# A change to a kernel

A Trainium2 kernel in raw Bass. Each change is traced through the code before it is run; then its result is given, and at the end why.

## The inputs

The reference program's inputs, by name, type and shape:

~~~text
x: float32 [6250, 128]
src: int32 [200000]
dst: int32 [200000]
L0_gnn_w: float32 [256, 128]
L0_gnn_a: float32 [128, 1]
L1_gnn_W: float32 [128, 128]
L1_gnn_A_left: float32 [4, 32, 1]
L1_gnn_A_right: float32 [4, 32, 1]
L1_gnn_residual_projection: float32 [128, 128]
~~~

## The kernel

This version passes the check below. Parts that the changes do not touch are left out, as marked.

~~~python
from contextlib import ExitStack
import concourse.bass as bass
from concourse import mybir
F32 = mybir.dt.float32
BF16 = mybir.dt.bfloat16
I32 = mybir.dt.int32
U32 = mybir.dt.uint32
ALU = mybir.AluOpType
ACT = mybir.ActivationFunctionType
AX = mybir.AxisListType
RMAX = bass.bass_isa.ReduceOp.max
P = 128
C = 128
HEADS = 4
# ... lines 15 to 26 left out
class Stage(ExitStack):
# ... lines 28 to 30 left out
    def semaphore(self, name):
# ... lines 32 to 56 left out
PAIRS = 25
SCORE_COLS = 32
GX = 7
LOADS_1, AHEAD_1 = 3, 5
LANES = 2
# ... lines 62 to 75 left out
        to = to.rearrange("p (a n l) -> p a n l", n=2, l=P)[:, :, 0, :]
# ... lines 77 to 79 left out
def bin_windows(nc, k, PQ, rows, wide_rows, src_rows, X, x, src, dst, e0):
    NB, RING, E = NBK, 3, dst.shape[0]
    LANE_G, BLK_G, SUB_B, SUB_T, SPREADS = 8, 7, 7, 6, 4
    HALF, LATE = W_T // 2, 8
    EARLY = W_T - LATE
    SAME, FIRST, SECOND = 37 * W_T, FIRST_WINDOWS, 4
    F32R = mybir.dt.float32r
    with Stage(nc) as ctx:
        def sb(name, shape, dt=F32):
            return ctx.enter_context(nc.sbuf_tensor(f"bin_{name}", shape, dt))
        def ps(name, shape, dt=F32):
            return ctx.enter_context(nc.psum_tensor(f"bin_{name}", shape, dt))
        s = {n: ctx.semaphore("bin_" + n) for n in (
            "keyed", "chain", "spread", "key_spread", "onehot", "same", "base", "base_summed", "picked", "ranked",
            "rank_summed", "rank_spread", "away", "lanes", "late_lanes", "payload", "slots", "raw", "turned", "bytes", "x_turned",
            "x_in_sbuf", "const", "product", "high", "rest", "low")}
# ... lines 96 to 107 left out
        far, minus_one, negated = sb("away_from_rank", [P, LATE, P], BF16), sb("minus_one", [P, 1]), sb("negated", [P, P], F32R)
# ... lines 109 to 125 left out
        with nc.Block() as block:
# ... lines 127 to 152 left out
            def _(dve):
# ... lines 154 to 214 left out
                nc.vector.memset(minus_one[:], -1.0)
                nc.vector.tensor_scalar(negated[:], k.ident[:], -1.0, None, ALU.mult).then_inc(s["const"], 1)
# ... lines 217 to 238 left out
            def _(pe):
# ... lines 240 to 246 left out
                def rank(n):
# ... lines 248 to 259 left out
                    halves = eq.rearrange("p (h x) -> p h x", h=2)
                    for t in range(0, 9, 3):
                        nc.tensor.matmul(counts[:, 0:3, :].rearrange("p j (h c) -> p h j c", h=2)[:, :, :, 9:18], k.ident_b[:],
                                         halves[:, :, t * W_T:(t + 3) * W_T].rearrange("p h (i t) -> p h i t", t=W_T)[:, :, :, 9:18],
# ... lines 264 to 302 left out
                def take_off(n):
                    if n == 0:
                        pe.wait_ge(s["const"], 1)
# ... lines 306 to 323 left out
            def _(act):
                def spread_key(n):
# ... lines 326 to 331 left out
                    for a in range(3):
                        ins = nc.scalar.copy(wide[:, n % SPREADS, a], k.placed[:, a, n, :].unsqueeze(2).to_broadcast([P, W_T, BLK_G]))
# ... lines 334 to 336 left out
                    nc.scalar.copy(key_b, k.key[:, n, :].unsqueeze(2).to_broadcast([P, W_T, HALF])).then_inc(s["key_spread"], 1)
                def take_base(n):
# ... lines 339 to 341 left out
                    nc.scalar.copy(base_sum[:], base_ps).then_inc(s["base_summed"], 1)
                def measure_ranks(n):
                    if n >= 1:
                        act.wait_ge(s["late_lanes"], n)
                    for t in range(LATE):
                        ins = nc.scalar.activation(far[:, t, :], k.iota_b[:], ACT.Abs, scale=-1.0,
                                                   bias=rank_sum[:, n % 2, EARLY + t:EARLY + t + 1])
                    ins.then_inc(s["away"], 1)
                def place_late(n):
# ... lines 351 to 353 left out
                    nc.scalar.activation(lanes[:, EARLY:W_T], far[:], ACT.Relu, scale=-1.0, bias=k.one_col[:]).then_inc(s["late_lanes"], 1)
                def spread_rank(n):
# ... lines 356 to 358 left out
                    nc.scalar.copy(rank_b[:, 0:EARLY], rank_sum[:, n % 2, 0:EARLY].unsqueeze(2).to_broadcast([P, EARLY, LANE_G])
                                   ).then_inc(s["rank_spread"], 1)
                def take_raw(n):
# ... lines 362 to 364 left out
                    if n == 0:
                        act.wait_ge(s["const"], 1)
                    nc.scalar.activation(k.SL[:, :, n, 0:NB], slots_ps.rearrange("p (a b) -> p a b", a=2), ACT.Identity, bias=minus_one[:])
                    nc.scalar.copy(raw[:, n % 2, :], slots_ps).then_inc(s["raw"], 1)
                def take_bytes(n):
# ... lines 370 to 372 left out
                    nc.scalar.copy(as_rows[0:2 * NB, n % 2, :], turned)
                    nc.scalar.copy(as_bytes[0:2 * NB, n % 2, :], turned).then_inc(s["bytes"], 1)
                def take_x(n):
# ... lines 376 to 378 left out
                    nc.scalar.copy(xt[:, n % 2, :], xps).then_inc(s["x_in_sbuf"], 1)
                def take_high(n):
                    act.wait_ge(s["product"], n + 1)
                    nc.scalar.copy(PQ[:, n, 0, :], prod[:, n % 2, 0:2 * C]).then_inc(s["high"], 1)
                def take_low(n):
                    act.wait_ge(s["rest"], n + 1)
                    nc.scalar.copy(PQ[:, n, 1, :], prod[:, n % 2, 0:2 * C]).then_inc(s["low"], 1)
# ... lines 386 to 410 left out
def score_edges(nc, k, PQ, rows, lane_rows, X, e0, den_out, flag, edges):
    NB, PER = NBK, 13
    R = PAIRS * PER
    HOTS, EARLY, RING = 3, 3, 4
# ... lines 415 to 422 left out
    with Stage(nc) as ctx:
        def sb(name, shape, dt=F32):
            return ctx.enter_context(nc.sbuf_tensor(f"sc_{name}", shape, dt))
        def ps(name, shape, dt=F32):
            return ctx.enter_context(nc.psum_tensor(f"sc_{name}", shape, dt))
        s = {n: ctx.semaphore("sc_" + n) for n in (
            "const", "chain", "hot", "away", "late_hot", "z", "positive", "leaky", "dotted", "kept", "turned", "exp", "part_high", "part_rest", "part_middle", "parts", "staged", "lane_hot", "added", "opened",
# ... lines 430 to 444 left out
        halves = (slice(0, PAIRS), slice(PAIRS, NB))
# ... lines 446 to 497 left out
        with nc.Block() as block:
# ... lines 499 to 514 left out
            def _(dve):
# ... lines 516 to 544 left out
                def lane_hot(pair, i):
                    group = lane_group(pair, i)
                    o, b0 = den_items(pair)[i]
                    if o == 0 and group >= LANES:
                        dve.wait_ge(s["added"], items_through(group - LANES))
                        dve.wait_ge(k.lanes_stored[group % LANES], 16 * (group // LANES))
# ... lines 551 to 556 left out
                nc.vector.memset(den_out[:, NB:], 1.0).then_inc(s["const"], 1)
                def has_edge(h):
                    rows = halves[h].stop - halves[h].start
                    return ohs[:].rearrange("p h i o l -> p (h i o l)")[:, 0:rows * NB].rearrange("p (a b) -> p a b", b=NB)
                def find_edges(h):
                    if h >= 1:
                        dve.wait_ge(s["counted"], h)
                    ch.link(nc.vector.tensor_scalar(has_edge(h), k.SLs[:, halves[h], 0:NB], 0.0, None, ALU.is_ge))
# ... lines 565 to 597 left out
            def _(pe):
# ... lines 599 to 646 left out
                pe.wait_ge(s["const"], 1)
# ... lines 648 to 666 left out
            def _(act):
                def make(r):
# ... lines 669 to 673 left out
                    nc.scalar.activation(away[:, :, 0:nw, :], bytes_of(r)[:, EARLY, :, 0:nw, :], ACT.Abs,
                                         bias=k.part_neg[:, 0:1]).then_inc(s["away"], 1)
# ... lines 676 to 678 left out
                    nc.scalar.activation(hot[:, r % HOTS, EARLY, :, 0:nw, :], away[:, :, 0:nw, :], ACT.Relu,
                                         bias=k.one_col[:, 0:1], scale=-1.0).then_inc(s["late_hot"], 1)
# ... lines 681 to 689 left out
                def keep(pair):
# ... lines 691 to 693 left out
                    nc.scalar.copy(dots[:], dps[:, pair % 2, :]).then_inc(s["kept"], 1)
# ... lines 695 to 706 left out
                def take_high(pair):
# ... lines 708 to 711 left out
                    nc.scalar.copy(ep[:, pair % 2, 0:nw, :, 0], e0[:, n0:n0 + nw, 0:NB]).then_inc(s["part_high"], 1)
                def take_middle(pair):
                    nw = 2 if pair < PAIRS - 1 else 1
                    act.wait_ge(s["part_rest"], pair + 1)
                    nc.scalar.copy(ep[:, pair % 2, 0:nw, :, 1], rest_of(pair)).then_inc(s["part_middle"], 1)
                def stage(pair):
# ... lines 718 to 720 left out
                    nc.scalar.copy(lane_pairs[:, pair % 2, 0:nw], k.SL[:, 0, 2 * pair:2 * pair + nw, 0:NB].unsqueeze(3)
                                   .to_broadcast([P, nw, NB, 2])).then_inc(s["staged"], 1)
                def store_lanes(pair, g):
                    group, nw = pair * 7 + g, (2 if pair < PAIRS - 1 else 1)
                    act.wait_ge(s["lane_hot"], items_through(group))
                    act.dma_start(lane_rows[GX * g:GX * g + GX, :, 2 * pair:2 * pair + nw, :].rearrange("b p n l -> p b n l"),
                                  ohs[:, group % LANES, :, 0:nw, :]).then_inc(k.lanes_stored[group % LANES], 16)
                act.wait_ge(s["const"], 1)
# ... lines 729 to 751 left out
def layer0_sums(nc, k, parts, xs, den, src_rows, e0, X, S, mean_var):
    NB, PER = NBK, NBK // GX
    R = NB * PER
    RING, LOADS, SPLIT = 3, 4, 4
    BY_SCALAR = (2, 4, 6)
    F32R = mybir.dt.float32r
    with Stage(nc) as ctx:
        def sb(name, shape, dt=F32):
            return ctx.enter_context(nc.sbuf_tensor(f"l0_{name}", shape, dt))
        def ps(name, shape, dt=F32):
            return ctx.enter_context(nc.psum_tensor(f"l0_{name}", shape, dt))
        s = {n: ctx.semaphore("l0_" + n) for n in (
            "chain", "scaled", "scaled_late", "part_high", "part_rest", "part_middle", "part_low",
            "hot", "staged", "lane", "lane_wide", "gathered", "messages", "late_messages", "high", "low", "added", "taken", "summed", "stats")}
        loaded = [ctx.semaphore(f"l0_loaded{h}") for h in range(LOADS)]
        rden = sb("rden", [P, k.NI])
        got = sb("got", [P, LOADS, GX * P], BF16)
        hot = sb("src_onehot", [P, RING, GX, P], BF16)
        lane, lane_wide = sb("lane", [P, 2, GX, P], BF16), sb("lane_wide", [P, 2, GX, P], F32R)
        lane_pairs = sb("lane_pairs", [P, 2, NB, 2], BF16)
        msg, halves = sb("messages", [P, 2, GX, C]), sb("message_halves", [P, 2, SPLIT, 2, C], F32R)
        stats = sb("stats", [P, 2, 6])
        gps = ps("gathered", [P, 2, 1024])
        acc = ps("acc", [P, 2, 512])
        def chunk(c):
            return slice(c * GX, (c + 1) * GX)
        def wait_scaled(eng, c):
            late = len([i for i in BY_SCALAR if i <= c])
            if c in BY_SCALAR:
                eng.wait_ge(s["scaled_late"], late)
            else:
                eng.wait_ge(s["scaled"], c + 1 - late)
        with nc.Block() as block:
            @block.sync
            def _(sp):
                for u in range(R):
                    n, g = divmod(u, PER)
                    if u >= LOADS:
# ... lines 790 to 795 stand in the diff
                def scale(c):
                    nc.vector.tensor_tensor(xs[:, chunk(c), :], X[:, chunk(c), :],
                                            rden[:, chunk(c)].unsqueeze(2).to_broadcast([P, GX, C]), ALU.mult).then_inc(s["scaled"], 1)
                def part_rest(c):
                    wait_scaled(dve, c)
                    dve.wait_ge(s["part_high"], c + 1)
                    nc.vector.tensor_tensor(xs[:, chunk(c), :], xs[:, chunk(c), :], parts[:, chunk(c), 0, :], ALU.subtract
                                            ).then_inc(s["part_rest"], 1)
                def part_low(c):
                    dve.wait_ge(s["part_middle"], c + 1)
                    nc.vector.tensor_tensor(parts[:, chunk(c), 2, :], xs[:, chunk(c), :], parts[:, chunk(c), 1, :], ALU.subtract
                                            ).then_inc(s["part_low"], 1)
                def make(u):
                    dve.wait_ge(loaded[u % LOADS], 16 * (u // LOADS + 1))
                    if u >= RING:
                        dve.wait_ge(s["gathered"], u - RING + 1)
                    nc.vector.tensor_scalar(hot[:, u % RING].rearrange("p i l -> p (i l)"), got[:, u % LOADS], k.part1[:, 0:1],
                                            None, ALU.is_equal).then_inc(s["hot"], 1)
                def weigh(t):
                    n, g = divmod(t, PER)
                    dve.wait_ge(s["gathered"], t + 1)
                    if t >= 2:
                        dve.wait_ge(s["low"], t - 1)
                    nc.vector.tensor_tensor(msg[:, t % 2, 0:SPLIT], gps[:, t % 2, 0:SPLIT * P].rearrange("p (i c) -> p i c", i=SPLIT),
                                            e0[:, n, g * GX:g * GX + SPLIT].unsqueeze(2).to_broadcast([P, SPLIT, C]), ALU.mult
                                            ).then_inc(s["messages"], 1)
                def take_low(t):
                    dve.wait_ge(s["high"], t + 1)
                    nc.vector.tensor_tensor(halves[:, t % 2, :, 1, :], msg[:, t % 2, 0:SPLIT], halves[:, t % 2, :, 0, :], ALU.subtract
                                            ).then_inc(s["low"], 1)
                def take(n):
                    dve.wait_ge(s["added"], (n + 1) * PER)
                    nc.vector.tensor_reduce(S[:, n, :], acc[:, n % 2, 0:2 * C].rearrange("p (q c) -> p c q", q=2), AX.X, ALU.add
                                            ).then_inc(s["taken"], 1)
                def measure(n):
                    dve.wait_ge(s["summed"], n + 1)
# ... lines 832 to 873 left out
            def _(pool):
                for n in range(NB):
                    pool.wait_ge(s["taken"], n + 1)
                    nc.gpsimd.tensor_tensor(X[:, n, :], X[:, n, :], S[:, n, :], ALU.add).then_inc(s["summed"], 1)
            @block.tensor
            def _(pe):
# ... lines 880 to 892 left out
                def add_up(t):
# ... lines 894 to 896 left out
                    if g == 0 and n >= 2:
                        pe.wait_ge(s["taken"], n - 1)
                    for i in range(SPLIT, GX):
                        nc.tensor.matmul(acc[:, n % 2, 0:C], lane_wide[:, t % 2, i, :].bitcast(F32), msg[:, t % 2, i, :],
                                         start=(g == 0 and i == SPLIT), stop=False, skip_group_check=True)
                    pe.wait_ge(s["low"], t + 1)
                    for i in range(SPLIT):
                        last = g == PER - 1 and i == SPLIT - 1
                        ins = nc.tensor.matmul(acc[:, n % 2, 0:2 * C], lane_wide[:, t % 2, i, :],
                                               halves[:, t % 2, i].rearrange("p h c -> p (h c)"), start=False, stop=last,
# ... lines 907 to 914 left out
            def _(act):
# ... lines 916 to 919 left out
                def part_high(c):
                    wait_scaled(act, c)
                    nc.scalar.copy(parts[:, chunk(c), 0, :], xs[:, chunk(c), :]).then_inc(s["part_high"], 1)
                def part_middle(c):
                    act.wait_ge(s["part_rest"], c + 1)
                    nc.scalar.copy(parts[:, chunk(c), 1, :], xs[:, chunk(c), :]).then_inc(s["part_middle"], 1)
                def widen(t):
                    act.wait_ge(s["lane"], t + 1)
                    if t >= 2:
                        act.wait_ge(s["added"], t - 1)
                    nc.scalar.copy(lane_wide[:, t % 2], lane[:, t % 2]).then_inc(s["lane_wide"], 1)
                def weigh_late(t):
# ... lines 932 to 935 left out
                    for i in range(SPLIT, GX):
# ... lines 937 to 940 left out
                def take_high(t):
                    act.wait_ge(s["messages"], t + 1)
                    nc.scalar.copy(halves[:, t % 2, :, 0, :], msg[:, t % 2, 0:SPLIT]).then_inc(s["high"], 1)
                def stage(n):
                    if n >= 2:
                        act.wait_ge(s["lane"], (n - 1) * PER)
                    nc.scalar.copy(lane_pairs[:, n % 2], k.SL[:, 1, n, 0:NB].unsqueeze(2).to_broadcast([P, NB, 2])
# ... lines 948 to 956 left out
                widen(0)
                for t in range(R):
# ... lines 959 to 967 left out
                    if t + 1 < R:
                        widen(t + 1)
# ... lines 970 to 982 left out
    to, arrives, _ = place_of_rows(k, got, S, u)
    sp.dma_start(to.rearrange("p a x -> p (a x)"),
                 wide_rows[g, 2 * b:2 * b + 2].rearrange("a i l -> (a i l)").partition_broadcast(P)).then_inc(arrives, 16)
def norm_and_project(nc, k, X, mean_var, hp, R, got, S, wide_rows):
    NB, PER = NBK, 3
    HW, W = C + 2 * HEADS, 2 * C + 2 * HEADS
    G = -(-NB // PER)
    with Stage(nc) as ctx:
        def sb(name, shape, dt=F32):
            return ctx.enter_context(nc.sbuf_tensor(f"np_{name}", shape, dt))
# ... lines 993 to 1005 left out
        with nc.Block() as block:
# ... lines 1007 to 1065 left out
            def _(act):
                def take_turned(g):
# ... lines 1068 to 1070 left out
                    nc.scalar.copy(xt[:, g % 2, 0:count(g), :], tps[:, g % 2, 0:count(g) * C].rearrange("p (i c) -> p i c", c=C)
                                   ).then_inc(s["turned_in_sbuf"], 1)
                def take_high(g):
                    act.wait_ge(s["product"], g + 1)
                    nc.scalar.copy(hp[:, blocks(g), 0, :], product(g)).then_inc(s["high"], 1)
                def keep(g):
                    nc.scalar.copy(R[:, blocks(g), :], rps[:, g % 2, 0:count(g) * C].rearrange("p (i c) -> p i c", c=C)
                                   ).then_inc(s["kept"], 1)
                def take_middle(g):
                    act.wait_ge(s["rest"], g + 1)
                    nc.scalar.copy(hp[:, blocks(g), 1, :], rest[:, g % 2, 0:count(g), :]).then_inc(s["middle"], 1)
                act.wait_ge(s["chain"], 1)
                nc.scalar.activation(dev[:], dev[:], ACT.Sqrt).then_inc(s["deviation"], 1)
                take_turned(0)
                for g in range(G):
                    if g + 1 < G:
                        take_turned(g + 1)
                    take_high(g)
                    keep(g)
                    take_middle(g)
def layer1(nc, k, hp, got, wide_rows, lane_rows, spare, X, S, den4):
    NB, PER, AHEAD, LOADS = NBK, NBK // GX, 10, 4
    R = NB * PER
    RING = AHEAD + 1
    CW, HP, FIRST = C + HEADS, 3 * HEADS, 28
    SPLIT, F32R = 6, mybir.dt.float32r
    with Stage(nc) as ctx:
        def sb(name, shape, dt=F32):
            return ctx.enter_context(nc.sbuf_tensor(f"l1_{name}", shape, dt))
        def ps(name, shape, dt=F32):
            return ctx.enter_context(nc.psum_tensor(f"l1_{name}", shape, dt))
        s = {n: ctx.semaphore("l1_" + n) for n in (
            "chain", "const", "hot", "scored", "absent", "first_read", "last_read", "first_lifted", "last_lifted", "top", "all", "negated", "exp", "lane_wide", "gathered",
            "messages", "last_message", "weights", "high", "low", "added", "taken", "summed")}
        hot = sb("onehot", [P, RING + 2, GX, P], BF16)
        src_hot, dst_hot = hot[:, 0:2], hot[:, 2:]
        arrived = [ctx.semaphore(f"l1_lanes_arrived{h}") for h in range(LOADS)]
        absent, never, exp_ready = sb("absent", [P, 2, NB], BF16), sb("never", [P, P], BF16), sb("exp_ready", [P, 1])
# ... lines 1109 to 1115 stand in the diff
        acc = ps("acc", [P, 2, 512])
        with nc.Block() as block:
            @block.sync
            def _(sp):
                def load_lanes(t):
                    b, g = divmod(t, PER)
                    if t >= LOADS:
                        sp.wait_ge(s["lane_wide"], t - LOADS + 1)
                    sp.dma_start(lane[:, t % LOADS], lane_rows[b, :, GX * g:GX * g + GX, :]).then_inc(arrived[t % LOADS], 16)
                for u in range(LOADS_1 + AHEAD_1, R):
                    turn = (u - LOADS_1 - AHEAD_1) // LOADS_1
# ... lines 1127 to 1134 stand in the diff
                        load_lanes(u - AHEAD - 2 + LOADS - 1)
                for t in range(R - AHEAD - 2 + LOADS - 1, R):
                    load_lanes(t)
            @block.vector
            def _(dve):
                ch = Chain(dve, s["chain"])
                def make(u):
                    rows, arrived, count = place_of_rows(k, got, S, u)
                    dve.wait_ge(arrived, count)
                    if u >= RING:
                        dve.wait_ge(s["gathered"], u - RING + 1)
                    if u >= 2:
                        dve.wait_ge(s["scored"], u - 1)
                    at, to = u % 2, 2 + u % RING
                    nc.vector.tensor_scalar(hot[:, at:to + 1:to - at].rearrange("p a i l -> p a (i l)"), rows,
                                            k.part1[:, 0:1], None, ALU.is_equal).then_inc(s["hot"], 1)
                def take_scores(b, bank, i, j):
                    nc.vector.tensor_reduce(
                        parts[:, i:j, :], sps[:, bank, 0:(j - i) * HP].rearrange("p (i q e) -> p i e q", q=3, e=HEADS),
                        AX.X, ALU.add).then_inc(s["last_read" if bank else "first_read"], 1)
                def lift(b, bank, i, j):
                    dve.wait_ge(s["last_read" if bank else "first_read"], b + 1)
                    if b >= 2:
                        dve.wait_ge(s["exp"], b - 1)
                    flat = parts[:, i:j, :].rearrange("p i e -> p (i e)")
                    nc.vector.scalar_tensor_tensor(out=score[:, b % 2, i:j, :].rearrange("p i e -> p (i e)"), in0=flat, scalar=ALPHA,
                                                   in1=flat, op0=ALU.mult, op1=ALU.max
# ... lines 1162 to 1166 left out
                    take_scores(b, 0, 0, FIRST)
                def take_last(b):
                    dve.wait_ge(s["scored"], (b + 1) * PER)
                    if b >= 1:
                        dve.wait_ge(s["last_lifted"], b)
                    take_scores(b, 1, FIRST, NB)
                def find_top(b):
                    dve.wait_ge(s["first_lifted"], b + 1)
                    dve.wait_ge(s["last_lifted"], b + 1)
                    if b >= 2:
                        dve.wait_ge(s["all"], b - 1)
                    nc.vector.tensor_reduce(top[:, b % 2:b % 2 + 1], score[:, b % 2].rearrange("p i e -> p (i e)"), AX.X, ALU.max
                                            ).then_inc(s["top"], 1)
                def weigh(t):
                    b, g = divmod(t, PER)
                    dve.wait_ge(s["gathered"], t + 1)
                    if g == 0:
                        dve.wait_ge(s["exp"], b + 1)
                    if t >= 2:
                        dve.wait_ge(s["low"], t - 1)
                    w = GX - 1
                    nc.vector.tensor_tensor(
                        msg[:, t % 2, 0:w, 0:C].rearrange("p i (e d) -> p i e d", e=HEADS),
                        gps[:, t % 2, 0:w * P].rearrange("p (i e d) -> p i e d", i=w, e=HEADS),
                        weight[:, b % 2, g * GX:g * GX + w, :].unsqueeze(3).to_broadcast([P, w, HEADS, D]), ALU.mult
                    ).then_inc(s["messages"], 1)
                def take_low(t):
# ... lines 1194 to 1202 stand in the diff
                        make(t + AHEAD)
                    if (t + 2) % PER == 0 and 0 <= (t + 2) // PER < NB:
                        take_last((t + 2) // PER)
                        lift((t + 2) // PER, 1, FIRST, NB)
                        find_top((t + 2) // PER)
                    if 0 <= t < R:
                        weigh(t)
                    if (t + 4) % PER == 0 and 0 <= (t + 4) // PER < NB:
# ... lines 1211 to 1232 stand in the diff
                        pool.wait_ge(s["added"], t - 1)
                    pool.wait_ge(s["hot"], min(t + AHEAD, R - 1) + 1)
                    nc.gpsimd.tensor_copy(lane_wide[:, t % 2], lane[:, t % LOADS]).then_inc(s["lane_wide"], 1)
                pool.wait_ge(s["const"], 2)
# ... lines 1237 to 1249 stand in the diff
                    nc.tensor.matmul(sps[:, bank, 0:(j - i) * HP].rearrange("p (i c) -> p i c", c=HP)[:, :, 0:HEADS], never[:],
                                     absent[:, b % 2, i:j].unsqueeze(2).to_broadcast([P, j - i, HEADS]), start=True, stop=False,
                                     skip_group_check=True)
                def add_scores(u):
                    b, g = divmod(u, PER)
                    if g == 0:
                        pe.wait_ge(s["absent"], b + 1)
                        if b >= 1:
                            pe.wait_ge(s["first_read"], b)
                        exclude(b, 0, 0, FIRST)
                    if g == FIRST // GX:
                        if b >= 1:
                            pe.wait_ge(s["last_read"], b)
                        exclude(b, 1, FIRST, NB)
                    pe.wait_ge(s["hot"], u + 1)
                    for i in range(GX):
                        n = g * GX + i
                        bank, at = (0, n) if n < FIRST else (1, n - FIRST)
                        o = sps[:, bank, at * HP:(at + 1) * HP]
                        nc.tensor.matmul(o, dst_hot[:, u % RING, i, :], hp[:, n, :, C + HEADS:C + 2 * HEADS], start=False, stop=False,
                                         skip_group_check=True)
                        ins = nc.tensor.matmul(o, src_hot[:, u % 2, i, :], hp[:, b, :, C:C + HEADS], start=False,
                                               stop=(n in (FIRST - 1, NB - 1)), skip_group_check=True)
                    ins.then_inc(s["scored"], 1)
                def gather(t):
                    b, g = divmod(t, PER)
                    if t >= 2:
                        pe.wait_ge(s["messages"], t - 1)
                        pe.wait_ge(s["last_message"], t - 1)
                    for i in range(GX):
                        for q in range(3):
                            ins = nc.tensor.matmul(gps[:, t % 2, i * P:(i + 1) * P], dst_hot[:, t % RING, i, :],
                                                   hp[:, g * GX + i, q, 0:C], start=(q == 0), stop=(q == 2))
                    ins.then_inc(s["gathered"], 1)
                def add_up(t):
                    b, g = divmod(t, PER)
                    pe.wait_ge(s["messages"], t + 1)
# ... lines 1287 to 1293 stand in the diff
                        nc.tensor.matmul(acc[:, b % 2, 0:CW], lane_wide[:, t % 2, i, :].bitcast(F32), msg[:, t % 2, i, :],
                                         start=(g == 0 and i == SPLIT), stop=False, skip_group_check=True)
                    pe.wait_ge(s["low"], t + 1)
                    for i in range(SPLIT):
                        last = g == PER - 1 and i == SPLIT - 1
                        ins = nc.tensor.matmul(acc[:, b % 2, 0:2 * CW], lane_wide[:, t % 2, i, :],
                                               halves[:, t % 2, i].rearrange("p h c -> p (h c)"), start=False, stop=last,
                                               skip_group_check=True)
                    ins.then_inc(s["added"], 1)
                pe.wait_ge(s["const"], 1)
                for t in range(-AHEAD, R):
                    if t + AHEAD < R:
                        add_scores(t + AHEAD)
                    if 0 <= t + 2 < R:
                        gather(t + 2)
                    if t >= 0:
                        add_up(t)
            @block.scalar
            def _(act):
                def find_absent(b):
                    if b >= 2:
                        act.wait_ge(s["scored"], (b - 1) * PER)
                    nc.scalar.activation(absent[:, b % 2], k.SL[:, 0, 0:NB, b], ACT.Relu, scale=-1.0).then_inc(s["absent"], 1)
                def exponent(b):
                    act.wait_ge(s["all"], b + 1)
                    if b >= 2:
                        act.wait_ge(s["exp"], b - 1)
                    nc.scalar.activation(neg[:, b % 2:b % 2 + 1], k.m_all[:, b:b + 1], ACT.Copy, scale=-1.0).then_inc(s["negated"], 1)
                    act.wait_ge(s["negated"], b + 1)
                    if b >= 2:
                        act.wait_ge(s["messages"], (b - 1) * PER)
                        act.wait_ge(s["last_message"], (b - 1) * PER)
                        act.wait_ge(s["weights"], (b - 1) * PER)
                    nc.scalar.activation(weight[:, b % 2], score[:, b % 2], ACT.Exp, bias=neg[:, b % 2:b % 2 + 1]
                                         ).then_inc(s["exp"], 1)
                def copy_weights(t):
                    b, g = divmod(t, PER)
                    if g == 0:
                        act.wait_ge(s["exp"], b + 1)
                    if t >= 2:
                        act.wait_ge(s["added"], t - 1)
                        act.wait_ge(s["low"], t - 1)
                    nc.scalar.copy(msg[:, t % 2, :, C:CW], weight[:, b % 2, g * GX:(g + 1) * GX, :]).then_inc(s["weights"], 1)
                def take_high(t):
                    act.wait_ge(s["messages"], t + 1)
                    act.wait_ge(s["weights"], t + 1)
                    if t >= 2:
                        act.wait_ge(s["added"], t - 1)
                    nc.scalar.copy(halves[:, t % 2, :, 0, :], msg[:, t % 2, 0:SPLIT, :]).then_inc(s["high"], 1)
                def weigh_last(t):
                    b, g = divmod(t, PER)
                    i, n = GX - 1, g * GX + GX - 1
                    for e in range(HEADS):
                        ins = nc.scalar.activation(msg[:, t % 2, i, e * D:(e + 1) * D], gps[:, t % 2, i * P + e * D:i * P + (e + 1) * D],
                                                   ACT.Copy, scale=weight[:, b % 2, n, e:e + 1])
# ... lines 1349 to 1359 stand in the diff
                for t in range(-4, R + 4):
                    if (t + 1) % PER == 0 and 0 <= (t + 1) // PER < NB:
                        exponent((t + 1) // PER)
                    if 0 <= t < R:
                        copy_weights(t)
                        take_high(t)
                        weigh_last(t)
                    if t >= 0 and (t - 2) % PER == 0 and (t - 2) // PER + 2 < NB:
# ... lines 1368 to 1373 stand in the diff
    def __init__(self, nc, k, ctx, tag, src, dst):
        self.tag = tag
        self.T = src.shape[0] // EP
        self.ITERS = self.T // (2 * G)
        assert self.ITERS * 2 * G == self.T
        self.NP = k.NI * P
        def sb(name, shape, dt=F32):
            return ctx.enter_context(nc.sbuf_tensor(f"{tag}_{name}", shape, dt))
        self.src, self.dst = sb("src", [P, self.T], I32), sb("dst", [P, self.T], I32)
        self.below = sb("below", [P, P])
        self.dummy = sb("own_row", [P, 1])
        self.idx_a, self.idx_b = sb("idx_a", [P, 2, G], U32), sb("idx_b", [P, 2, G], U32)
        self.ga, self.gb = sb("rows_a", [P, 2, G, C]), sb("rows_b", [P, 2, G, C])
        self.wk, self.wk2, self.wk3 = (sb(n, [P, G, C]) for n in ("work1", "work2", "work3"))
        self.bank_a = ctx.enter_context(nc.psum_tensor(f"{tag}_bank_a", [P, 2, 512], F32))
        self.bank_b = ctx.enter_context(nc.psum_tensor(f"{tag}_bank_b", [P, 2, 512], F32))
        self.bank_c = ctx.enter_context(nc.psum_tensor(f"{tag}_bank_c", [P, 512], F32))
        self.turns = ctx.semaphore(f"{tag}_pool_turns")
        self.accs = [nc.dram_tensor(f"{tag}_acc{c}", (self.NP + P, C), F32, kind="Internal").ap()
                     for c in range(COPIES)]
        self.prepare(nc, k, ctx, src, dst)
    def table(self, nc, name, width):
        return nc.dram_tensor(f"{self.tag}_{name}", (self.NP, width), F32, kind="Internal").ap()
    def blocks(self, table):
        return table[0:self.NP].rearrange("(b p) c -> p b c", p=P)
    def prepare(self, nc, k, ctx, src, dst):
        tag = self.tag
# ... lines 1401 to 1405 left out
        with nc.Block() as block:
# ... lines 1407 to 1412 left out
            def _(act):
                act.wait_ge(ready, 1)
                for acc in self.accs:
                    act.dma_start(self.blocks(acc), zero[:]).then_inc(zs, 16)
# ... lines 1417 to 1428 left out
def general_project(nc, k, g, name, X, weights, stores):
    width = weights.shape[1]
    tag = f"{g.tag}_{name}"
    with Stage(nc) as ctx:
        def pair(n):
            return [ctx.semaphore(f"{tag}_{n}{h}") for h in range(2)]
# ... lines 1435 to 1438 left out
        PER = 16 * len(stores)
        with nc.Block() as block:
# ... lines 1441 to 1462 left out
            def _(act):
# ... lines 1464 to 1466 left out
                with act.Fori(0, k.NI // 2) as it:
                    for h in range(2):
                        act.wait_ge(turned[h], it + 2)
                        act.wait_ge(mul[h], it + 1)
                        nc.scalar.copy(xt[:, h, :], g.bank_a[:, h, 0:C]).then_inc(xt_ok[h], 1)
                        act.wait_ge(mul[h], it + 2)
                        nc.scalar.copy(stage[:, h, :], g.bank_b[:, h, 0:width]).then_inc(staged[h], 1)
# ... lines 1474 to 1477 left out
def general_scores(nc, k, g, tab_a, tab_b, width, combine, steps):
    with Stage(nc) as ctx:
        def pair(n):
            return [ctx.semaphore(f"{g.tag}_score_{n}{h}") for h in range(2)]
        idx_ready, gathered, used = (pair(n) for n in ("indices", "gathered", "used"))
        chain = ctx.semaphore(f"{g.tag}_score_chain")
        PER = 16 * 2 * G
        with nc.Block() as block:
            @block.scalar
            def _(act):
                with act.Fori(0, g.ITERS) as it:
                    for h in range(2):
                        act.wait_ge(used[h], it + 1)
                        for idx, edges in ((g.idx_a, g.src), (g.idx_b, g.dst)):
                            nc.scalar.copy(idx[0:EP, h, :], edges[0:EP, bass.ds(it * (2 * G) + h * G, G)]
# ... lines 1493 to 1518 left out
def general_denominators(nc, k, g, weight, heads, prepare_weights, den):
    HI, K = k.NI, 4
    L, W = g.T // (2 * K), heads * HI
    with Stage(nc) as ctx:
        def sb(name, shape, dt=F32):
            return ctx.enter_context(nc.sbuf_tensor(f"{g.tag}_den_{name}", shape, dt))
        def sem(name):
            return ctx.semaphore(f"{g.tag}_den_{name}")
# ... lines 1527 to 1530 left out
        hot, taken = ([sem(f"{n}{h}") for h in range(2)] for n in ("onehot", "taken"))
        with nc.Block() as block:
# ... lines 1533 to 1536 left out
            def _(dve):
# ... lines 1538 to 1546 left out
                with dve.Fori(0, L) as it:
                    ch.enter(it)
                    for h in range(2):
                        t0 = it * (2 * K) + h * K
                        dve.wait_ge(taken[h], it + 1)
# ... lines 1552 to 1568 left out
            def _(pe):
                pe.wait_ge(zeros, 1)
                nc.tensor.matmul(g.bank_c[:, 0:W], k.ones[:], zero[:], start=True, stop=False).then_inc(opened, 1)
                for h in range(2):
                    pe.sem_inc(taken[h], 1)
                with pe.Fori(0, L) as it:
                    for h in range(2):
# ... lines 1576 to 1579 left out
                        ins.then_inc(taken[h], 1)
                nc.tensor.matmul(g.bank_c[:, 0:W], k.ones[:], zero[:], start=False, stop=True).then_inc(closed, 1)
def general_sums(nc, k, g, table, pick, key, weigh, S, R):
    with Stage(nc) as ctx:
        def sb(name, shape, dt=F32):
            return ctx.enter_context(nc.sbuf_tensor(f"{g.tag}_sum_{name}", shape, dt))
        def sem(name):
            return ctx.semaphore(f"{g.tag}_sum_{name}")
# ... lines 1588 to 1590 left out
        idx_ready, gathered, msg_ready, diag_ready, rows_ready, same_ready, summed, out_ready = (pair(n) for n in (
# ... lines 1592 to 1594 left out
        PER, STEPS = 16 * G, 7
# ... lines 1596 to 1598 left out
        with nc.Block() as block:
            @block.scalar
            def _(act):
                for h in range(2):
                    act.sem_inc(out_ready[h], 1)
                with act.Fori(0, g.ITERS) as it:
                    for h in range(2):
                        act.wait_ge(msg_ready[h], it + 1)
                        nc.scalar.copy(g.idx_a[0:EP, h, :], pick[0:EP, bass.ds(it * (2 * G) + h * G, G)]
                                       ).then_inc(idx_ready[h], 1)
                    for h in range(2):
                        act.wait_ge(summed[h], it + 2)
                        for c in range(COPIES):
                            act.wait_ge(scattered[c], it * (16 * SPI) + 16)
                        nc.scalar.copy(g.gb[0:EP, h], sums).then_inc(out_ready[h], 1)
# ... lines 1614 to 1642 left out
            def _(dve):
# ... lines 1644 to 1647 left out
                with dve.Fori(0, g.ITERS) as it:
                    ch.enter(it)
                    for h in range(2):
# ... lines 1651 to 1658 left out
                        dve.wait_ge(summed[1 - h], it + h + 1)
# ... lines 1660 to 1676 left out
            def _(pe):
                for h in range(2):
                    pe.sem_inc(summed[h], 1)
                with pe.Fori(0, g.ITERS) as it:
                    for h in range(2):
# ... lines 1682 to 1694 left out
                        ins.then_inc(summed[h], 1)
# ... lines 1696 to 1747 left out
def general_layer1(nc, k, src, dst, X, S, R, den4):
    with Stage(nc) as ctx:
# ... lines 1750 to 1775 left out
        general_denominators(nc, k, g, lambda q, t0, n: s1[0:EP, bass.ds(t0, n), q], HEADS,
                             lambda: nc.scalar.activation(flat, flat, ACT.Exp, bias=top[0:EP, 1:2]), den)
# ... lines 1778 to 1782 left out
        with nc.Block() as block:
# ... lines 1784 to 1788 left out
            def _(dve):
                nc.vector.memset(k.m_all[:], 0.0)
                nc.vector.tensor_copy(den4[:], den[:].rearrange("p (e b) -> p b e", e=HEADS))
# ... lines 1792 to 1800 left out
def load_and_place(nc, k, sb, X, x, src, dst, w0, a0, w1, a_left, a_right, w_res):
# ... lines 1802 to 1812 left out
    with Stage(nc) as ctx:
        psum = ctx.enter_context(nc.psum_tensor("const_psum", [P, 512], F32))
        wpsum = ctx.enter_context(nc.psum_tensor("win_psum", [P, 512], F32))
        s = {n: ctx.semaphore("const_" + n) for n in (
            "dst_loaded", "weights_loaded", "zeroed", "offsets", "iota", "chain", "counted", "summed", "w_ready", "w_turned", "w_turned_in_sbuf",
            "w_attention")}
        with nc.Block() as block:
# ... lines 1820 to 1843 left out
            def _(dve):
# ... lines 1845 to 1873 left out
                dve.wait_ge(s["summed"], 1)
# ... lines 1875 to 1887 left out
            def _(pe):
                pe.wait_ge(s["counted"], 1)
                nc.tensor.matmul(wpsum[:, 0:NW], k.ones[0:SAMPLED, :], count[0:SAMPLED, :], start=True, stop=True).then_inc(s["summed"], 1)
# ... lines 1891 to 1897 left out
    NB = k.NI
# ... lines 1899 to 1909 left out
    NB = k.NI
# ... lines 1911 to 1945 left out
def elu_and_norm(nc, k, X, S, R, den4, eps, out):
    NB, PER, BANKS, N = NBK, 4, 8, out.shape[0]
# ... lines 1948 to 1950 left out
    with Stage(nc) as ctx:
        def sb(name, shape, dt=F32):
            return ctx.enter_context(nc.sbuf_tensor(f"fin_{name}", shape, dt))
        s = {n: ctx.semaphore("fin_" + n) for n in (
            "chain", "gap", "decay", "divided", "summed", "negative", "positive", "exponent", "elu", "added", "added_late", "stats", "variance",
# ... lines 1956 to 1975 left out
        with nc.Block() as block:
# ... lines 1977 to 1987 left out
            def _(dve):
                ch = Chain(dve, s["chain"])
                def divide(g):
                    v = S[:, blocks(g), :].rearrange("p b (e d) -> p (b e) d", e=HEADS)
                    nc.vector.tensor_tensor(v, v, den4[:, blocks(g), :].rearrange("p b e -> p (b e)").unsqueeze(2)
                                            .to_broadcast([P, count(g) * HEADS, D]), ALU.mult).then_inc(s["divided"], 1)
                def add_residual(g):
                    dve.wait_ge(s["divided"], g + 1)
                    nc.vector.tensor_tensor(flat(S, g), flat(S, g), flat(R, g), ALU.add).then_inc(s["summed"], 1)
# ... lines 1997 to 2040 left out
                ch.link(nc.vector.scalar_tensor_tensor(out=den4[:], in0=eps[:, 1:].unsqueeze(2).to_broadcast([P, k.NI, HEADS]),
                                                       scalar=SM_EPS, in1=den4[:], op0=ALU.mult, op1=ALU.add))
                for c in (slice(0, 2 * PER), slice(2 * PER, NB)):
                    ch.link(nc.vector.reciprocal(den4[:, c, :], den4[:, c, :]))
# ... lines 2045 to 2088 left out
            def _(act):
                def negative(g):
                    act.wait_ge(s["summed"], g + 1)
# ... lines 2092 to 2095 left out
                def root(j):
                    act.wait_ge(s["variance"], j + 1)
                    nc.scalar.activation(dev[:, batch(j)], squares[:, batch(j)], ACT.Sqrt, scale=1.0 / C, bias=ln_eps[:]
# ... lines 2099 to 2103 left out
                def norm(g):
                    for i in range(count(g)):
                        n = g * PER + i
                        ins = nc.scalar.activation(X[:, n, :], before_norm(g, i), ACT.Identity,
                                                   scale=rstd[:, n:n + 1], bias=shift[:, n:n + 1])
# ... lines 2109 to 2124 left out
def gnn_program(nc, x, src, dst, w0, a0, w1, a_left, a_right, w_res, out):
# ... lines 2126 to 2130 left out
    with Stage(nc) as ctx:
        def sb(name, shape, dt=F32):
            return ctx.enter_context(nc.sbuf_tensor(name, shape, dt))
        X = sb("X", [P, k.NI, C])
# ... lines 2135 to 2145 left out
        k.lanes_stored = [ctx.semaphore(f"lanes_stored{h}") for h in range(LANES)]
        k.lane_stores = [len(range(h, 7 * PAIRS, LANES)) for h in range(LANES)]
# ... lines 2148 to 2179 left out
        S, R, den4 = sb("S", [P, k.NI, C]), sb("R", [P, k.NI, C]), sb("den4", [P, k.NI, HEADS])
# ... lines 2181 to 2184 left out
        def binned_layer1():
            with ExitStack() as scope:
# ... lines 2187 to 2189 left out
                layer1(nc, k, hp, got, wide_rows, lane_rows, e0[:].rearrange("p a b -> p (a b)"), X, S, den4)
        either(nc, "layer0", binned, 1, binned_layer0,
               lambda: general_layer0(nc, k, src, dst, X, a0, S, R, e0))
        def norm_and_general_layer1():
            add_and_norm(nc, k, "norm0", X, S)
            general_layer1(nc, k, src, dst, X, S, R, den4)
            lower_by_one(nc, X)
        either(nc, "layer1", binned, 1, binned_layer1, norm_and_general_layer1)
        elu_and_norm(nc, k, X, S, R, den4, eps, out)
# ... lines 2199 to 2216 left out
~~~

## The check

Each version is built for the chip and then run in the instruction-level simulator with its race detector on. The run must end, and the outputs must be finite and agree with the reference within bounds. A version can fail by a data race, a semaphore race, a deadlock, NaN or inf, wrong values, a read of memory that it has not written, or a refusal by the build. The simulator fills memory that was never written with NaN and refuses most reads of bytes that still belong to an earlier tile. The race detector takes semaphore waits and drains, with what follows from them, as order. Queue order serves between TensorE's matmuls and transposes, except in the row-tile case below; on another engine it does not order a compute instruction's write after an earlier compute instruction's read, whatever the distance. It also counts as data races, when nothing orders them, two engines on one PSUM bank and 32-partition quadrant, reads included; two matmuls from different row tiles of one tiling mode into one bank and quadrant; and two Pool instructions in which different Q7 cores both read or both write the same 16 partitions, the cores being counted from each operand's start partition. A wait on an engine's compute instruction covers its earlier compute instructions. Most reads of SBUF or PSUM bytes last written under another tensor's name are refused, padding included.

## Change 1, to the kernel above

~~~diff
--- before.py
+++ after.py
@@ -790,6 +790,8 @@
                         sp.wait_ge(s["hot"], u - LOADS + 1)
                     sp.dma_start(got[:, u % LOADS], src_rows[n, g * GX:(g + 1) * GX].rearrange("b l -> (b l)").partition_broadcast(P)
                                  ).then_inc(loaded[u % LOADS], 16)
+                for h in range(len(k.lanes_stored)):
+                    sp.wait_ge(k.lanes_stored[h], 16 * k.lane_stores[h])
             @block.vector
             def _(dve):
                 ch = Chain(dve, s["chain"])
@@ -1109,7 +1111,7 @@
         parts, score, weight = sb("score_parts", [P, NB, HEADS]), sb("score", [P, 2, NB, HEADS]), sb("weight", [P, 2, NB, HEADS])
         top, neg = sb("top", [P, 2]), sb("negated", [P, 2])
         lane, lane_wide = sb("lane", [P, LOADS, GX, P], BF16), sb("lane_wide", [P, 2, GX, P], F32R)
-        halves, lows = sb("message_halves", [P, 2, SPLIT, 2, CW], F32R), sb("low_sums", [P, 2, CW])
+        halves, minus_one = sb("message_halves", [P, 2, SPLIT, 2, CW], F32R), sb("minus_one", [P, 1])
         msg = spare[:, 0:2 * GX * CW].rearrange("p (h i c) -> p h i c", h=2, c=CW)
         gps = ps("gathered", [P, 2, 1024])
         sps = ps("scores", [P, 2, 512])
@@ -1127,8 +1129,6 @@
                     sp.wait_ge(s["hot"], u - LOADS_1 + 1 if turn else u - LOADS_1 - AHEAD_1 + 1)
                     load_rows(sp, k, got, S, wide_rows, u)
                     if u == LOADS_1 + AHEAD_1:
-                        for h in range(len(k.lanes_stored)):
-                            sp.wait_ge(k.lanes_stored[h], 16 * k.lane_stores[h])
                         for t in range(LOADS - 1):
                             load_lanes(t)
                     if u >= AHEAD + 2:
@@ -1194,9 +1194,14 @@
                     dve.wait_ge(s["high"], t + 1)
                     nc.vector.tensor_tensor(halves[:, t % 2, :, 1, :], msg[:, t % 2, 0:SPLIT, :], halves[:, t % 2, :, 0, :],
                                             ALU.subtract).then_inc(s["low"], 1)
+                def add_low(b):
+                    dve.wait_ge(s["taken"], b + 1)
+                    nc.vector.tensor_tensor(S[:, b, :], S[:, b, :], acc[:, b % 2, CW:CW + C], ALU.add)
+                    nc.vector.tensor_tensor(den4[:, b, :], den4[:, b, :], acc[:, b % 2, CW + C:2 * CW], ALU.add).then_inc(s["summed"], 1)
                 nc.vector.tensor_scalar(never[:], k.ident_b[:], NEVER, None, ALU.mult).then_inc(s["const"], 1)
                 nc.vector.memset(S[:, NB:, :], 0.0)
                 nc.vector.memset(den4[:, NB:, :], 1.0)
+                nc.vector.memset(minus_one[:], -1.0)
                 nc.vector.memset(k.m_all[:], NEVER).then_inc(s["const"], 1)
                 for t in range(-AHEAD, R + 1):
                     if t + AHEAD < R:
@@ -1211,22 +1216,16 @@
                         take_first((t + 4) // PER)
                     if t >= 1:
                         take_low(t - 1)
+                    if t >= PER and t % PER == 5:
+                        add_low(t // PER - 1)
                     if (t + 3) % PER == 0 and 0 <= (t + 3) // PER < NB:
                         lift((t + 3) // PER, 0, 0, FIRST)
-                dve.wait_ge(s["taken"], NB)
-                nc.vector.tensor_tensor(S[:, NB - 1, :], S[:, NB - 1, :], lows[:, (NB - 1) % 2, 0:C], ALU.add)
-                nc.vector.tensor_tensor(den4[:, NB - 1, :], den4[:, NB - 1, :], lows[:, (NB - 1) % 2, C:CW], ALU.add)
+                add_low(NB - 1)
             @block.gpsimd
             def _(pool):
-                def add_low(b):
-                    pool.wait_ge(s["taken"], b + 1)
-                    nc.gpsimd.tensor_tensor(S[:, b, :], S[:, b, :], lows[:, b % 2, 0:C], ALU.add)
-                    nc.gpsimd.tensor_tensor(den4[:, b, :], den4[:, b, :], lows[:, b % 2, C:CW], ALU.add).then_inc(s["summed"], 1)
                 def find_all(b):
                     pool.wait_ge(s["top"], b + 1)
                     nc.gpsimd.partition_all_reduce(k.m_all[:, b:b + 1], top[:, b % 2:b % 2 + 1], P, RMAX).then_inc(s["all"], 1)
-                def lower(b):
-                    nc.gpsimd.tensor_scalar(X[:, b, :], X[:, b, :], -1.0, None, ALU.add)
                 def widen(t):
                     pool.wait_ge(arrived[t % LOADS], 16 * (t // LOADS + 1))
                     if t >= 2:
@@ -1237,13 +1236,9 @@
                 find_all(0)
                 for t in range(R):
                     b, g = divmod(t, PER)
+                    widen(t)
                     if g == PER - 2 and b + 1 < NB:
                         find_all(b + 1)
-                    widen(t)
-                    if g == 4 and b >= 1:
-                        add_low(b - 1)
-                    if g == 1:
-                        lower(b)
             @block.tensor
             def _(pe):
                 def exclude(b, bank, i, j):
@@ -1287,7 +1282,7 @@
                     pe.wait_ge(s["weights"], t + 1)
                     pe.wait_ge(s["lane_wide"], t + 1)
                     if g == 0 and b >= 2:
-                        pe.wait_ge(s["taken"], b - 1)
+                        pe.wait_ge(s["summed"], b - 1)
                     for i in range(SPLIT, GX):
                         if i == GX - 1:
                             pe.wait_ge(s["last_message"], t + 1)
@@ -1349,11 +1344,11 @@
                     ins.then_inc(s["last_message"], 1)
                 def take(b):
                     act.wait_ge(s["added"], (b + 1) * PER)
-                    if b >= 2:
-                        act.wait_ge(s["summed"], b - 1)
-                    nc.scalar.copy(lows[:, b % 2, :], acc[:, b % 2, CW:2 * CW])
                     nc.scalar.copy(S[:, b, :], acc[:, b % 2, 0:C])
                     nc.scalar.copy(den4[:, b, :], acc[:, b % 2, C:CW]).then_inc(s["taken"], 1)
+                def lower(b):
+                    nc.scalar.activation(X[:, b, :], X[:, b, :], ACT.Identity, bias=minus_one[:])
+                act.wait_ge(s["const"], 2)
                 nc.scalar.activation(exp_ready[:], k.one_col[:], ACT.Exp)
                 find_absent(0)
                 find_absent(1)
@@ -1368,6 +1363,8 @@
                         find_absent((t - 2) // PER + 2)
                     if (t - 3) % PER == 0 and 1 <= (t - 3) // PER:
                         take((t - 3) // PER - 1)
+                    if 0 <= t < R and t % PER == 1:
+                        lower(t // PER)
 G = 8
 COPIES = 4
 class General:
~~~

### Trace

**Step 1. Hunks in order.**
- `layer0_sums`, sp: after the load loop, waits on `k.lanes_stored[h]` for `16 * k.lane_stores[h]`.
- `layer1` allocation: `lows` [P,2,CW] goes and `minus_one` [P,1] comes.
- `layer1` sp: the `lanes_stored` waits at `u == LOADS_1 + AHEAD_1` go.
- DVE: new `add_low(b)` reads PSUM `acc`, updates `S` and `den4`, increments `summed`; `minus_one` is memset.
- DVE loop: `add_low` runs at `t % PER == 5`; the tail becomes `add_low(NB - 1)`.
- Pool: `add_low` and `lower` go; `widen(t)` now precedes `find_all(b + 1)`.
- PE `add_up`: waits on `summed` in place of `taken`.
- ACT: `take` loses the `summed` wait and the `lows` copy; `lower` is added with a `const` wait.
- ACT loop: `lower(t // PER)` at `t % PER == 1`.

**Step 2. Constants.** PAIRS = 25 with a last pair of one block gives NB = 49. GX = 7, so PER = 7 and R = 343. CW = 132 and 2·CW = 264. `acc` is [P,2,512] fp32, 2 KiB per half, one bank for each parity of b.

**Step 3. Moved `lanes_stored` wait.** Can sp read `lane_rows` before the stores have landed? The 175 stores split into 88 and 87, and `lane_stores` holds `len(range(h, 7 * PAIRS, LANES))`, the same numbers. They are issued in `score_edges` by `act.dma_start(lane_rows...)`. The layer-1 reads are issued by the same sp, in `load_lanes`, after the layer-0 wait. The Trainium skill's DMA page says that once the full increment has arrived the data has landed, and that the issuing engine should wait before the dependent DMA. sp does so, only earlier.

Could layer 1 take the binned branch without layer 0 having taken it? Both `either` calls test `binned` against 1. The body of `binned_layer0` is left out; the printed names put `layer0_sums` there. The semaphores come from the outer `gnn_program` context, and the value waited for is the final one.

Does the wait hang layer 0? The stores need only `lane_hot`, met inside `score_edges`, so nothing in layer 0 feeds them.

**Step 4. `minus_one`.** Its name becomes `l1_minus_one`, distinct from `bin_minus_one`. `lows` gave up 1056 bytes per partition, so space shrinks. The write is `nc.vector.memset(minus_one[:], -1.0)`, before the memset of `k.m_all` that makes the second `const` increment. ACT executes `act.wait_ge(s["const"], 2)`, and a wait on that later DVE instruction covers the earlier one. The other increment is on `never`, so 2 needs both. DVE reaches them with no prior wait, so ACT does not stall there.

**Step 5. `add_low` operands.** `S[:, b, :]` is SBUF [P,128] and `acc[:, b % 2, CW:CW + C]` is PSUM [P,128]: one PSUM input, which VectorE is allowed, and an fp32 SBUF output. The second instruction uses columns 260:264 against `den4[:, b, :]`, four wide. Both fit within 264. Those columns are written by the `halves` matmuls into `acc[:, b % 2, 0:2 * CW]`, so the read finds written data.

**Step 6. Bank order, b = 0.** Is ACT on bank 0 when DVE reads it? `take(0)` waits `added >= 7`, copies `S`, then copies `den4` with `.then_inc(s["taken"], 1)`. DVE waits `taken >= 1`, so both ACT reads and both SBUF writes are finished. PE is then on bank 1 (b = 1). It returns to bank 0 at t = 14 and must see `summed >= 1`, raised by the second instruction of `add_low(0)`. That covers the first too. It also implies `taken >= 1`, so the old order against ACT survives. The next ACT use of bank 0, `take(2)`, waits `added >= 21`, behind that PE work.

The last trip: b = 48 at t = 336 needs `summed >= 47`, which is `add_low(46)`, run by DVE at t = 334. `add_low(47)` comes at t = 341 and `add_low(48)` after the loop. Every b from 0 to 48 appears once.

**Step 7. Does the new DVE wait close a cycle?** DVE t = 12 waits `taken >= 1`. ACT reaches `take(0)` at t = 10. Just before it, DVE t = 12 has run `take_low(11)`, which waits `high >= 12`, given by ACT at t = 11, after `take(0)` in ACT's queue. So the wait is nearly met already.

What does DVE at t = 12 need from PE? `make(22)` needs `gathered >= 12` and `scored >= 21`; `take_last(2)` needs `scored >= 21` (u = 20, PE trip 10); `weigh(12)` needs `gathered >= 13` (PE trip 10). `low >= 11` is DVE's own. PE blocks for `summed >= 1` only at trip 14. ACT at t = 10 needs `added >= 9` and `messages >= 11`, both earlier. No cycle forms. At the tail ACT calls `take(48)` at t = 346, inside `range(-4, R + 4)`, with `added >= 343` from PE's last trip, and DVE then finishes.

**Step 8. `S` as a landing place for rows.** `place_of_rows` takes `S`, and its body is left out. Could the new DVE writes of `S[:, b, :]` meet an earlier DVE read of rows there? `add_low(b)` writes only what `take(b)` has written just before, and `take(0)` follows `added >= 7`, hence `add_up(6)`. That needs `lane_wide >= 7`, and `widen(6)` waits `hot >= 17`. All makes through u = 16 are finished by then, the prefetched ones with them, and the chain reaches DVE through `taken`.

**Step 9. Pool reordering.** At t = 5, `widen(5)` wants `hot >= 16`, `added >= 4` and `arrived[1] >= 32`; `find_all(1)` then wants `top >= 2`. DVE makes u = 15 before `find_top(1)` in the same trip, and `added >= 4` comes from PE trip 3. ACT's `exponent(1)` is at t = 6, after both. `lane_wide` slot reuse is still held by `added`, and `top` reuse by `all`. With the two removed Pool bodies went only the wait on `taken`, which guarded `lows` and `S`; neither is touched by Pool now.

**Step 10. `lower` on ACT.** It runs at t = 1, 8, …, 337, covering b = 0..48 once each. `X` has no other user among the printed `layer1` lines, since `msg` lies in `spare`, which is `e0`. The activation is `1 * X + (-1)` with a [P,1] bias, exact in meaning to the old add. Is the table a problem beside Exp? The ScalarE page says cheap functions such as identity are in every set, so no wrong entry is read. Each block is read and written by one instruction. Later use is in `elu_and_norm`, a separate stage.

**Step 11. Dropped `summed` wait in `take`.** It protected `lows[:, b % 2]`, which no longer exists. `S[:, b]` and `den4[:, b]` are written by ACT once per b, so no reuse is left unguarded.

**Step 12. Weighing.** No fault remains. The riskiest new access is the DVE read of `acc[:, b % 2, CW:CW + C]` against PE's restart of that bank; `pe.wait_ge(s["summed"], b - 1)` closes it, with `dve.wait_ge(s["taken"], b + 1)` closing the ACT side. Residual doubt lies in the left-out branch bodies around `lanes_stored`. The forecast is a pass.

Verdict before the run: it passes the check (chance of passing: 91 in 100).

### Result

The version passed the check. It also gave the right result on a Trainium2 chip.

## Why change 1 passed

A near version failed with a data race:

~~~text
RaceCondition: Single-core race (core 0)
WRITE(l1_minus_one) without proper synchronization with prior op READ(sc_lane_onehot) that updates lanes_stored1 to 1392, but this WRITE only waited on lanes_stored1 >= 1376. The prior op is SDMA packets on HWDGE queue of Activation (qActDynamicHW) engines 0,1,2,3,4,5,6,7,8,9,10,11,12,13,14,15 (#175 on engine 0).
[cut]
~~~

From that version to this one:

~~~diff
--- before.py
+++ after.py
@@ -791,4 +791,6 @@
                     sp.dma_start(got[:, u % LOADS], src_rows[n, g * GX:(g + 1) * GX].rearrange("b l -> (b l)").partition_broadcast(P)
                                  ).then_inc(loaded[u % LOADS], 16)
+                for h in range(len(k.lanes_stored)):
+                    sp.wait_ge(k.lanes_stored[h], 16 * k.lane_stores[h])
             @block.vector
             def _(dve):
@@ -1128,6 +1130,4 @@
                     load_rows(sp, k, got, S, wide_rows, u)
                     if u == LOADS_1 + AHEAD_1:
-                        for h in range(len(k.lanes_stored)):
-                            sp.wait_ge(k.lanes_stored[h], 16 * k.lane_stores[h])
                         for t in range(LOADS - 1):
                             load_lanes(t)
~~~

The easiest break is reuse of SBUF, not `acc`. `sc_lane_onehot` belongs to `score_edges`, and ACT-queue DMAs read it as `ohs` in `store_lanes`. The message shows that `l1_minus_one` lies on its bytes.

The final store on `lanes_stored1` is group 173: 87 stores, full count 1392. DVE's last wait on that semaphore is in `lane_hot`, `16 * (group // LANES)` = 16 · 86 = 1376, exactly the message's number. In the near version only sp waited for 1392, inside layer 1 at `u == LOADS_1 + AHEAD_1`, while DVE reached `nc.vector.memset(minus_one[:], -1.0)` without any wait. That write after a DMA read had no order.

In this version `sp.wait_ge(k.lanes_stored[h], 16 * k.lane_stores[h])` stands at the end of the layer-0 sync program. Likely the end of that `nc.Block()` passes it to every engine before layer 1 starts; that code is not printed, but the race is gone.

In the kernel before the change, `lows` was allocated in this position. Its first write came in `take(0)`, behind `added`, `lane_wide`, `arrived` and so sp's wait. The rule, from the message and the DMA page: only the full semaphore increment shows that a DMA is finished.

The trace in hindsight. The forecast was right, but the trace missed the main risk. Step 3 gave the moved wait only one purpose, the `lane_rows` read in `load_lanes`; its counts 88 and 87 are right. Step 4 noted that DVE reaches the memset "with no prior wait" and never asked who last read those bytes.

Step 12 is false: "The riskiest new access is the DVE read of `acc[:, b % 2, CW:CW + C]`". The riskiest is the memset of `minus_one`, which raced in the near version at 1376 against 1392.

Steps 6, 7 and 9 recount correctly. Steps 3 and 8 rested partly on left-out bodies (`binned_layer0`, `place_of_rows`). The pass settles step 12's doubt about `lanes_stored` for these inputs.

To carry over. When a tensor in a later stage gets an earlier first write, or a wait for outstanding DMA stores moves, check that the new write follows the full completion count of every DMA still reading a previous stage's SBUF. A slot-reuse wait in that stage can stop one store short.
